# First version of a raw-semaphore AdaLN-style conditioned projection plus top-4 block-gated FFN, with float32r hi/lo split matmuls over 16 batches

A Trainium2 kernel in raw Bass, reviewed for correctness before it was run.

## The reference

~~~python
import numpy as np
import jax
import jax.numpy as jnp
def _softmax(x, axis=-1):
    return jax.nn.softmax(x, axis=axis)
def _gelu(x):
    return jax.nn.gelu(x, approximate=True)
def _silu(x):
    return jax.nn.silu(x)
def _sigmoid(x):
    return jax.nn.sigmoid(x)
def _layernorm(x, axis=-1, eps=1e-05):
    m = jnp.mean(x, axis=axis, keepdims=True)
    v = jnp.var(x, axis=axis, keepdims=True)
    return (x - m) / jnp.sqrt(v + eps)
def _scatter_add(tgt, idx, src, axis=0):
    return tgt.at[idx].add(src)
def _segment_sum(src, seg, n):
    return jax.ops.segment_sum(src, seg, n)
kernel_name = 'mk_adaln_ffn_d1_seqx_r2_b56b73'
def setup_inputs(seed: int=0):
    np.random.seed(seed)
    _w = jnp.asarray
    def _rec_inputs():
        import jax
        import jax.numpy as jnp
        _rk = jax.random.key(seed)
        x = -0.0003929 + 0.9999 * jax.random.normal(jax.random.fold_in(_rk, 1), (16, 512, 512), jnp.float32)
        _lenS = 512 - jax.random.randint(jax.random.fold_in(_rk, 7), (16,), 0, max(1, 512 // 4) + 1, jnp.int32)
        _lenS2 = 512 - jax.random.randint(jax.random.fold_in(_rk, 8), (16,), 0, max(1, 512 // 4) + 1, jnp.int32)
        fside_Bx1x1024x16_0 = 0.00222621 + 0.99962 * jax.random.normal(jax.random.fold_in(_rk, 11), (16, 1, 512, 16), jnp.float32)
        cond_1024 = -0.00745576 + 0.997402 * jax.random.normal(jax.random.fold_in(_rk, 12), (16, 512), jnp.float32)
        return (x, fside_Bx1x1024x16_0, cond_1024)
    x, fside_Bx1x1024x16_0, cond_1024 = _rec_inputs()
    def _L0_cond_setup():
        import jax, jax.numpy as jnp
        import numpy as np
        B, F_, IN, OUT, R = (32, 256, 512, 512, 16)
        key = jax.random.key(seed)
        ks = jax.random.split(key, 6)
        x = jax.random.normal(ks[0], (B, F_, IN), dtype=jnp.float32)
        u = jax.random.normal(ks[1], (B, 1, OUT, R), dtype=jnp.float32)
        v = jax.random.normal(ks[2], (B, 1, IN, R), dtype=jnp.float32)
        b = jax.random.normal(ks[3], (B, 1, OUT), dtype=jnp.float32)
        lim = 1.0 / np.sqrt(IN)
        W = jax.random.uniform(ks[4], (OUT, IN), minval=-lim, maxval=lim, dtype=jnp.float32)
        fc_bias = jax.random.uniform(ks[5], (OUT,), minval=-lim, maxval=lim, dtype=jnp.float32)
        return {'x': x, 'u': u, 'v': v, 'b': b, 'W': W, 'fc_bias': fc_bias}
    _L0_cond_all = _L0_cond_setup()
    _L0_cond_in = {k: v for k, v in _L0_cond_all.items() if k in ('W', 'fc_bias')}
    del _L0_cond_all
    def _L0_ffn_setup():
        import jax, jax.numpy as jnp
        import numpy as np
        N_BLOCKS = 16
        BLOCK = 128
        TOP_K = N_BLOCKS // 4
        key = jax.random.key(seed)
        ks = jax.random.split(key, 7)
        D, H = (512, 2048)
        s = lambda k, shape, scale: jax.random.normal(k, shape, dtype=jnp.float32) * scale
        return {'x': s(ks[0], (4, 2048, D), 1.0), 'w_router': s(ks[1], (D, N_BLOCKS), 0.03), 'b_router': s(ks[2], (N_BLOCKS,), 0.01), 'w1': s(ks[3], (H, D), 0.03), 'b1': s(ks[4], (H,), 0.01), 'w2': s(ks[5], (D, H), 0.03), 'b2': s(ks[6], (D,), 0.01)}
    _L0_ffn_all = _L0_ffn_setup()
    _L0_ffn_in = {k: v for k, v in _L0_ffn_all.items() if k in ('w_router', 'b_router', 'w1', 'b1', 'w2', 'b2')}
    del _L0_ffn_all
    return {'x': x, 'fside_Bx1x1024x16_0': fside_Bx1x1024x16_0, 'cond_1024': cond_1024, 'L0_cond_W': _L0_cond_in['W'], 'L0_cond_fc_bias': _L0_cond_in['fc_bias'], 'L0_ffn_w_router': _L0_ffn_in['w_router'], 'L0_ffn_b_router': _L0_ffn_in['b_router'], 'L0_ffn_w1': _L0_ffn_in['w1'], 'L0_ffn_b1': _L0_ffn_in['b1'], 'L0_ffn_w2': _L0_ffn_in['w2'], 'L0_ffn_b2': _L0_ffn_in['b2']}
def reference(x, fside_Bx1x1024x16_0, cond_1024, L0_cond_W, L0_cond_fc_bias, L0_ffn_w_router, L0_ffn_b_router, L0_ffn_w1, L0_ffn_b1, L0_ffn_w2, L0_ffn_b2):
    import jax
    import jax.numpy as jnp
    def _L0_cond_ref(x, u, v, b, W, fc_bias):
        import jax, jax.numpy as jnp
        import numpy as np
        B, F_, IN, OUT, R = (32, 256, 512, 512, 16)
        inch = x.shape[-1]
        r = v.shape[-1]
        z1 = jnp.einsum('bfi,bir->bfr', x, v[:, 0]) / inch
        z = jnp.einsum('bfr,bor->bfo', z1, u[:, 0]) / r
        y = jnp.einsum('bfi,oi->bfo', x, W) + fc_bias + z + b
        return jax.nn.gelu(y, approximate=False)
    def _L0_ffn_ref(x, w_router, b_router, w1, b1, w2, b2):
        import jax, jax.numpy as jnp
        import numpy as np
        N_BLOCKS = 16
        BLOCK = 128
        TOP_K = N_BLOCKS // 4
        orig_shape = x.shape
        D = orig_shape[-1]
        xf = x.reshape(-1, D)
        prob = jax.nn.softmax(xf @ w_router + b_router, axis=-1)
        _, idx = jax.lax.top_k(prob, TOP_K)
        mask = (idx[:, :, None] == jnp.arange(N_BLOCKS)[None, None, :]).any(axis=1)
        mask = mask.astype(x.dtype)
        w1b = w1.reshape(N_BLOCKS, BLOCK, D)
        b1b = b1.reshape(N_BLOCKS, BLOCK)
        w2b = jnp.transpose(w2.reshape(D, N_BLOCKS, BLOCK), (1, 2, 0))
        h = jax.nn.relu(jnp.einsum('nd,ebd->neb', xf, w1b) + b1b[None])
        y = jnp.einsum('neb,ebd,ne->nd', h, w2b, mask)
        y = y + b2[None, :]
        return y.reshape(orig_shape)
    x = x + _L0_ffn_ref(_L0_cond_ref(x, fside_Bx1x1024x16_0, fside_Bx1x1024x16_0, cond_1024[:, None, :], L0_cond_W, L0_cond_fc_bias), L0_ffn_w_router, L0_ffn_b_router, L0_ffn_w1, L0_ffn_b1, L0_ffn_w2, L0_ffn_b2)
    return x
_drawn_inputs = setup_inputs
def setup_inputs(seed=0):
    import zlib
    import numpy as np
    out = dict(_drawn_inputs(seed))
    spreads = {}
    factors = {'L0_ffn_b1': 8.0, 'L0_ffn_b2': 5.677}
    for name, (base, spread) in spreads.items():
        noise = np.random.default_rng([zlib.crc32(name.encode()), seed]).standard_normal(out[name].shape)
        drawn = base * np.exp(spread * noise) if base else spread * noise
        out[name] = jnp.asarray(drawn.astype(out[name].dtype))
    for name, factor in factors.items():
        out[name] = (out[name] * factor).astype(out[name].dtype)
    return out
~~~

## The kernel

A first version; none has passed the check yet.

The kernel folds the rank-16 term into the projection weight once per batch, then applies exact GELU. It routes each token to 4 of 16 FFN blocks and adds the gated FFN output to the residual. Each float32r operand is held as a high part and a low part, so three matmuls come close to fp32 products and keep the router's choice stable. Loads go through a four-slot staging ring. PE rotates over four working PSUM banks and four accumulator banks, PE, ACT, DVE and SP follow orders derived from `tensor_order()`, and all engines are synchronised by counting semaphores.

~~~python
from contextlib import ExitStack
import concourse.bass as bass
from concourse import mybir
P = 128
NT = 16
D = 512
NE = 16
KC = D // P
NTOK = 512
TOPK = 4
NSTAGE = 4
NBANK = 4
NHB = 3
ALU = mybir.AluOpType
ACT = mybir.ActivationFunctionType
AX = mybir.AxisListType
F32 = mybir.dt.float32
F32R = mybir.dt.float32r
BF16 = mybir.dt.bfloat16
LOWRANK_SCALE = 1.0 / (512 * 16)
KEEP = 3.3895313892515355e38
HI, LO = 0, 1
def tensor_order():
    out = [("we", 0, k) for k in range(KC)] + [("W", 0, c) for c in range(KC)]
    out += [("r", 0), ("lt", 0), ("f1", 0, 0), ("mt", 0), ("f1", 0, 1)]
    for t in range(NT):
        more = t + 1 < NT
        for e in range(12):
            out.append(("f1", t, e + 2))
            if more and 3 <= e + 2 <= 6:
                out.append(("we", t + 1, e - 1))
            out.append(("f2", t, e))
        if more:
            out += [("f1", t, 14), ("f1", t, 15)]
            out += [("W", t + 1, c) for c in range(KC)]
            out += [("f2", t, 12), ("r", t + 1), ("f2", t, 13), ("lt", t + 1), ("f2", t, 14),
                    ("f1", t + 1, 0), ("f2", t, 15), ("mt", t + 1), ("f1", t + 1, 1)]
        else:
            out += [("f1", t, 14), ("f2", t, 12), ("f1", t, 15), ("f2", t, 13), ("f2", t, 14), ("f2", t, 15)]
    return out
def side_order(order):
    out = [("F", 0)]
    for g in order:
        kind, t = g[0], g[1]
        if kind == "f2":
            if g[2] == 15:
                out.append(("y", t))
            continue
        if kind == "f1":
            e = g[2]
            if e == 0:
                continue
            if t == 0 and e + 1 < NE:
                out.append(("ws", e + 1))
            out.append(g)
            if t + 1 < NT:
                if e == 2:
                    out.append(("F", t + 1))
                if 7 <= e <= 10:
                    out.append(("x", t + 1, e - 7))
            if e != 15 or t + 1 == NT:
                out.append(("relu", t, e))
            continue
        if kind == "W" and t == 0 and g[2] == 0:
            out += [("x", 0, k) for k in range(KC)] + [("ws", 0)]
        out.append(g)
        if kind == "W" and g[2] == KC - 1 and t > 0:
            out.append(("relu", t - 1, 15))
        if kind == "r" and t == 0:
            out.append(("ws", 1))
        if kind == "mt":
            out += [("f1", t, 0), ("relu", t, 0)]
    return out
def stage_order(side):
    out = []
    for g in side:
        if g[0] == "F":
            out.append(g)
        elif g[0] == "we":
            out.append(g)
        elif g[0] == "x":
            out.append(g)
        elif g[0] == "ws":
            out += [("ws", g[1], 0), ("ws", g[1], 1)]
        elif g[0] == "y":
            out += [("y", g[1], c) for c in range(KC)]
    return out
def adaln_ffn(nc, xT, fT, condT, wT, fcT, wrT, br, w1T, b1T, w2T, b2T, outT):
    order = tensor_order()
    side = side_order(order)
    stage = stage_order(side)
    slot_of = {g: n for n, g in enumerate(stage)}
    banked = [g for g in order if g[0] != "f2"]
    bank_of = {g: n for n, g in enumerate(banked)}
    with ExitStack() as ctx:
        def sb(name, shape, dt):
            return ctx.enter_context(nc.sbuf_tensor(name, shape, dt))
        def sem(name):
            return ctx.enter_context(nc.semaphore(name))
        w1s = sb("w1s", [P, NE, 2, D], F32R)
        w2s = sb("w2s", [P, NE, 2, D], F32R)
        wls = sb("wls", [P, KC, 2, D], F32R)
        xs = sb("xs", [P, KC, 2, NTOK], F32R)
        gs = sb("gs", [P, KC, 2, NTOK], F32R)
        hs = sb("hs", [P, NHB, 2, NTOK], F32R)
        fa = sb("fa", [P, D], F32R)
        fb = sb("fb", [P, D], F32R)
        wrs = sb("wrs", [P, KC, 2 * NE], F32R)
        stg = sb("stg", [P, NSTAGE, D], F32)
        tv = sb("tv", [P, 2, NTOK], F32)
        tg = sb("tg", [P, 2, NTOK], F32)
        lgT = sb("lgT", [2 * NE, NTOK], F32)
        mrow = sb("mrow", [NE, NTOK], BF16)
        mflat = sb("mflat", [P, 4, NTOK], BF16)
        mbc = sb("mbc", [P, 2, NTOK], BF16)
        idb = sb("idb", [P, P], BF16)
        fold = sb("fold", [2 * NE, NE], F32)
        fcb = sb("fcb", [P, KC], F32)
        cnd = sb("cnd", [P, NT, KC], F32)
        gbias = sb("gbias", [P, NT, KC], F32)
        b1c = sb("b1c", [P, NE], F32)
        b2c = sb("b2c", [P, KC], F32)
        brc = sb("brc", [2 * NE, 1], F32)
        wrf = sb("wrf", [P, KC, NE], F32)
        lmax = sb("lmax", [P, 4], F32)
        lsub = sb("lsub", [P, 4, NE], F32)
        lexp = sb("lexp", [P, 4, NE], F32)
        lsum = sb("lsum", [P, 4], F32)
        lrec = sb("lrec", [P, 4], F32)
        prob = sb("prob", [P, 4, NE + 4], F32)
        top = sb("top", [P, 4, 8], F32)
        rep = sb("rep", [P, 4, NE + 4], F32)
        keep = sb("keep", [P, 4, NE], BF16)
        yb = [ctx.enter_context(nc.psum_tensor(f"yb{c}", [P, NTOK], F32)) for c in range(KC)]
        wb = [ctx.enter_context(nc.psum_tensor(f"wb{c}", [P, NTOK], F32)) for c in range(NBANK)]
        s_ld = [sem(f"s_ld{n}") for n in range(NSTAGE)]
        s_st = [sem(f"s_st{n}") for n in range(NSTAGE)]
        s_cld = sem("s_cld")
        s_z = sem("s_z")
        s_cst = sem("s_cst")
        s_gb = sem("s_gb")
        s_wrh = sem("s_wrh")
        s_wrl = sem("s_wrl")
        p_we, p_W, p_r, p_lt, p_mt = (sem(n) for n in ("p_we", "p_W", "p_r", "p_lt", "p_mt"))
        p_f1, p_f2, p_y = (sem(n) for n in ("p_f1", "p_f2", "p_y"))
        a_fa, a_fb, a_wh, a_xh, a_sh = (sem(n) for n in ("a_fa", "a_fb", "a_wh", "a_xh", "a_sh"))
        a_gel, a_relu, a_exp, a_mrow = (sem(n) for n in ("a_gel", "a_relu", "a_exp", "a_mrow"))
        v_fl, v_wa, v_wl, v_xl, v_sl = (sem(n) for n in ("v_fl", "v_wa", "v_wl", "v_xl", "v_sl"))
        v_gh, v_gl, v_t, v_l, v_lg = (sem(n) for n in ("v_gh", "v_gl", "v_t", "v_l", "v_lg"))
        v_mx, v_sub, v_k, v_keep, v_y = (sem(n) for n in ("v_mx", "v_sub", "v_k", "v_keep", "v_y"))
        g_bc = sem("g_bc")
        d_mask = sem("d_mask")
        def f2_done(t, e):
            if e == 15:
                return p_y, 4 * (t + 1)
            return p_f2, 15 * t + e + 1
        def bank_read(g):
            kind, t = g[0], g[1]
            if kind == "we":
                return v_wa, 4 * t + g[2] + 1
            if kind == "W":
                return a_gel, 4 * t + g[2] + 1
            if kind == "r":
                return v_lg, t + 1
            if kind == "lt":
                return v_sub, t + 1
            if kind == "mt":
                return a_mrow, t + 1
            return v_t, 16 * t + g[2] + 1
        def stage_read(n):
            g = stage[n]
            kind, t = g[0], g[1]
            if kind == "F":
                return v_fl, 3 * (t + 1)
            if kind == "we":
                return v_wl, 4 * t + g[2] + 1
            if kind == "x":
                return v_xl, 4 * t + g[2] + 1
            if kind == "ws":
                return v_sl, 2 * t + g[2] + 1
            return s_st[n % NSTAGE], 16 * len([m for m in range(n % NSTAGE, n + 1, NSTAGE) if stage[m][0] == "y"])
        def bank(g):
            return wb[bank_of[g] % NBANK]
        def piece(g):
            return stg[:, slot_of[g] % NSTAGE, :]
        def piece_in(g):
            n = slot_of[g]
            return s_ld[n % NSTAGE], 16 * (n // NSTAGE + 1)
        def waiter(eng):
            seen = {}
            def wait(pair):
                s, v = pair
                if v > 0 and seen.get(s.name, 0) < v:
                    seen[s.name] = v
                    eng.wait_ge(s, v)
            return wait
        block = ctx.enter_context(nc.Block())
        N_CLD = 7
        @block.sync
        def _(sp):
            wait = waiter(sp)
            def source(g):
                kind = g[0]
                if kind == "F":
                    return fT[g[1]]
                if kind == "we":
                    return wT[g[2]]
                if kind == "ws":
                    return (w1T, w2T)[g[2]][g[1]]
                return xT[g[1], g[2]]
            def load(n):
                if n >= NSTAGE:
                    wait(stage_read(n - NSTAGE))
                sp.dma_start(stg[:, n % NSTAGE, :], source(stage[n])).then_inc(s_ld[n % NSTAGE], 16)
            def store(n):
                _, t, c = stage[n]
                wait((v_y, 4 * t + c + 1))
                sp.dma_start(outT[t, c], stg[:, n % NSTAGE, :]).then_inc(s_st[n % NSTAGE], 16)
            for n in range(len(stage)):
                if n >= NSTAGE and stage[n - NSTAGE][0] == "y":
                    store(n - NSTAGE)
                load(n)
            for n in range(len(stage) - NSTAGE, len(stage)):
                store(n)
            for n in range(NSTAGE):
                mine = len([m for m in range(n, len(stage), NSTAGE) if stage[m][0] == "y"])
                sp.wait_ge(s_st[n], 16 * mine)
        @block.gpsimd
        def _(pool):
            wait = waiter(pool)
            pool.memset(idb[:, :], 0.0).then_inc(s_z, 1)
            pool.memset(fold[:, :], 0.0).then_inc(s_z, 1)
            wait((s_z, 2))
            pool.affine_select(out=idb[:, :], in_=idb[:, :], compare_op=ALU.not_equal, fill=1.0,
                               base=0, pattern=[[-1, P]], channel_multiplier=1).then_inc(s_cst, 1)
            pool.affine_select(out=fold[:, :], in_=fold[:, :], compare_op=ALU.not_equal, fill=1.0,
                               base=0, pattern=[[-1, NE]], channel_multiplier=1).then_inc(s_z, 1)
            wait((s_z, 3))
            pool.affine_select(out=fold[:, :], in_=fold[:, :], compare_op=ALU.not_equal, fill=1.0,
                               base=-NE, pattern=[[-1, NE]], channel_multiplier=1).then_inc(s_cst, 1)
            for i in range(NT * NE):
                t, e = divmod(i, NE)
                wait((d_mask, 64 * (t + 1)))
                if i >= 2:
                    wait((v_t, i - 1))
                q = 32 * (e // 4)
                pool.partition_broadcast(mbc[:, i % 2, :], mflat[q:q + 1, e % 4, :]).then_inc(g_bc, 1)
        @block.scalar
        def _(act):
            wait = waiter(act)
            for dst, src in ((fcb[:, :], fcT), (cnd[:, :, :], condT), (b1c[:, :], b1T), (b2c[:, :], b2T),
                             (wrf[:, :, :], wrT)):
                act.dma_start(dst, src).then_inc(s_cld, 16)
            wait((s_z, 4))
            act.dma_start(brc[0:NE, :], br).then_inc(s_cld, 16)
            wait((s_cld, 96))
            act.activation(wrs[:, :, 0:NE], wrf[:, :, :], ACT.Copy).then_inc(s_wrh, 1)
            for g in side:
                kind, t = g[0], g[1]
                if kind == "F":
                    wait(piece_in(g))
                    wait((p_we, 4 * t))
                    act.activation(fa[:, :], piece(g), ACT.Copy).then_inc(a_fa, 1)
                    act.activation(fb[0:64, :], piece(g)[0:64, :], ACT.Copy).then_inc(a_fb, 1)
                elif kind == "we":
                    wait((v_wa, 4 * t + g[2] + 1))
                    wait((p_W, 4 * t))
                    act.activation(wls[:, g[2], HI, :], piece(g), ACT.Copy).then_inc(a_wh, 1)
                elif kind == "x":
                    wait(piece_in(g))
                    wait((p_W, 4 * t))
                    act.activation(xs[:, g[2], HI, :], piece(g), ACT.Copy).then_inc(a_xh, 1)
                elif kind == "ws":
                    for j, w in enumerate((w1s, w2s)):
                        wait(piece_in(("ws", t, j)))
                        act.activation(w[:, t, HI, :], piece(("ws", t, j)), ACT.Copy).then_inc(a_sh, 1)
                elif kind == "W":
                    n = 4 * t + g[2]
                    wait((s_gb, 1))
                    wait((v_gl, n - 1))
                    wait((p_W, n + 1))
                    act.activation(tg[:, n % 2, :], bank(g)[:, :], ACT.Gelu,
                                   bias=gbias[:, t, g[2]:g[2] + 1]).then_inc(a_gel, 1)
                elif kind == "lt":
                    wait((v_sub, t + 1))
                    act.activation(lexp[:, :, :], lsub[:, :, :], ACT.Exp).then_inc(a_exp, 1)
                elif kind == "mt":
                    wait((p_mt, t + 1))
                    wait((d_mask, 64 * t))
                    act.activation(mrow[:, :], bank(g)[0:NE, :].bitcast(BF16)[:, 0:NTOK], ACT.Copy).then_inc(a_mrow, 1)
                    wait((g_bc, NE * t))
                    wait((a_mrow, t + 1))
                    for j in range(4):
                        act.dma_start(mflat[0:97:32, j, :], mrow[j:13 + j:4, :]).then_inc(d_mask, 16)
                elif kind == "relu":
                    i = NE * t + g[2]
                    wait((v_t, i + 1))
                    if i >= NHB:
                        wait(f2_done(*divmod(i - NHB, NE)))
                    act.activation(hs[:, i % NHB, HI, :], tv[:, i % 2, :], ACT.Relu).then_inc(a_relu, 1)
        @block.vector
        def _(dve):
            wait = waiter(dve)
            chain = [0]
            def step(ins):
                chain[0] += 1
                ins.then_inc(v_k, 1)
                wait((v_k, chain[0]))
            dve.memset(brc[:, :], 0.0).then_inc(s_z, 1)
            step(dve.memset(prob[:, :, :], -1.0))
            wait((s_cld, 96))
            dve.tensor_tensor(gbias[:, :, :], cnd[:, :, :],
                              fcb[:, :].unsqueeze(1).broadcast_to([P, NT, KC]), ALU.add).then_inc(s_gb, 1)
            wait((s_wrh, 1))
            dve.tensor_tensor(wrs[:, :, NE:2 * NE], wrf[:, :, :], wrs[:, :, 0:NE].bitcast(F32),
                              ALU.subtract).then_inc(s_wrl, 1)
            for g in side:
                kind, t = g[0], g[1]
                if kind == "F":
                    src = piece(g)
                    wait(piece_in(g))
                    wait((a_fb, t + 1))
                    dve.tensor_tensor(fb[64:128, :], src[64:128, :], fa[64:128, :].bitcast(F32),
                                      ALU.subtract).then_inc(v_fl, 1)
                    dve.tensor_tensor(fa[32:64, :], src[32:64, :], fa[32:64, :].bitcast(F32),
                                      ALU.subtract).then_inc(v_fl, 1)
                    wait((v_fl, 3 * t + 1))
                    dve.tensor_tensor(fa[96:128, :], src[96:128, :], fa[96:128, :].bitcast(F32),
                                      ALU.subtract).then_inc(v_fl, 1)
                elif kind == "we":
                    n = 4 * t + g[2]
                    wait((p_we, n + 1))
                    wait(piece_in(g))
                    dve.scalar_tensor_tensor(piece(g), bank(g)[:, :], LOWRANK_SCALE, piece(g),
                                             ALU.mult, ALU.add).then_inc(v_wa, 1)
                    wait((a_wh, n + 1))
                    dve.tensor_tensor(wls[:, g[2], LO, :], piece(g), wls[:, g[2], HI, :].bitcast(F32),
                                      ALU.subtract).then_inc(v_wl, 1)
                elif kind == "x":
                    wait((a_xh, 4 * t + g[2] + 1))
                    dve.tensor_tensor(xs[:, g[2], LO, :], piece(g), xs[:, g[2], HI, :].bitcast(F32),
                                      ALU.subtract).then_inc(v_xl, 1)
                elif kind == "ws":
                    for j, w in enumerate((w1s, w2s)):
                        wait((a_sh, 2 * t + j + 1))
                        dve.tensor_tensor(w[:, t, LO, :], piece(("ws", t, j)), w[:, t, HI, :].bitcast(F32),
                                          ALU.subtract).then_inc(v_sl, 1)
                elif kind == "W":
                    n = 4 * t + g[2]
                    wait((a_gel, n + 1))
                    wait((p_f1, NE * t))
                    dve.tensor_copy(gs[:, g[2], HI, :], tg[:, n % 2, :]).then_inc(v_gh, 1)
                    wait((v_gh, n + 1))
                    dve.tensor_tensor(gs[:, g[2], LO, :], tg[:, n % 2, :], gs[:, g[2], HI, :].bitcast(F32),
                                      ALU.subtract).then_inc(v_gl, 1)
                elif kind == "r":
                    wait((p_r, t + 1))
                    dve.tensor_scalar(lgT[:, :], bank(g)[0:2 * NE, :], brc[:, 0:1], None, ALU.add).then_inc(v_lg, 1)
                elif kind == "lt":
                    lg = bank(g)[:, 0:4 * NE].rearrange("p (q e) -> p q e", q=4)
                    wait((p_lt, t + 1))
                    dve.tensor_reduce(lmax[:, :], lg, AX.X, ALU.max).then_inc(v_mx, 1)
                    wait((v_mx, t + 1))
                    dve.tensor_tensor(lsub[:, :, :], lg, lmax[:, :].unsqueeze(2).broadcast_to([P, 4, NE]),
                                      ALU.subtract).then_inc(v_sub, 1)
                    wait((a_exp, t + 1))
                    step(dve.tensor_reduce(lsum[:, :], lexp[:, :, :], AX.X, ALU.add))
                    step(dve.reciprocal(lrec[:, :], lsum[:, :]))
                    step(dve.tensor_tensor(prob[:, :, 0:NE], lexp[:, :, :],
                                           lrec[:, :].unsqueeze(2).broadcast_to([P, 4, NE]), ALU.mult))
                    for q in range(4):
                        last = dve.max(top[:, q, :], prob[:, q, 0:NE])
                        if q < 3:
                            chain[0] += 1
                            last.then_inc(v_k, 1)
                    step(last)
                    step(dve.memset(top[:, :, TOPK:8], -1.0))
                    for q in range(4):
                        last = dve.match_replace(rep[:, q, :], top[:, q, :], prob[:, q, :], -2.0)
                        if q < 3:
                            chain[0] += 1
                            last.then_inc(v_k, 1)
                    step(last)
                    dve.tensor_scalar(keep[:, :, :], rep[:, :, 0:NE], -1.5, KEEP,
                                      ALU.is_lt, ALU.mult).then_inc(v_keep, 1)
                elif kind == "f1":
                    i = NE * t + g[2]
                    wait((p_f1, i + 1))
                    wait((g_bc, i + 1))
                    wait((v_l, i - 1))
                    dve.scalar_tensor_tensor(tv[:, i % 2, :], bank(g)[:, :], b1c[:, g[2]:g[2] + 1],
                                             mbc[:, i % 2, :], ALU.add, ALU.min).then_inc(v_t, 1)
                elif kind == "relu":
                    i = NE * t + g[2]
                    wait((a_relu, i + 1))
                    dve.scalar_tensor_tensor(hs[:, i % NHB, LO, :], tv[:, i % 2, :], 0.0,
                                             hs[:, i % NHB, HI, :].bitcast(F32), ALU.max,
                                             ALU.subtract).then_inc(v_l, 1)
                elif kind == "y":
                    for c in range(KC):
                        src = piece(("y", t, c))
                        wait(piece_in(("y", t, c)))
                        wait((p_y, 4 * t + c + 1))
                        dve.scalar_tensor_tensor(src, yb[c][:, :], b2c[:, c:c + 1], src,
                                                 ALU.add, ALU.add).then_inc(v_y, 1)
        @block.tensor
        def _(pe):
            wait = waiter(pe)
            def split3(out, pairs):
                n = 3 * len(pairs)
                terms = [(w(HI), x(HI)) for w, x in pairs] + [(w(LO), x(HI)) for w, x in pairs]
                terms += [(w(HI), x(LO)) for w, x in pairs]
                for j, (w, x) in enumerate(terms):
                    last = pe.matmul(out, w, x, start=(j == 0), stop=(j == n - 1))
                return last
            for g in order:
                kind, t = g[0], g[1]
                if kind != "f2":
                    n = bank_of[g]
                    if n >= NBANK:
                        wait(bank_read(banked[n - NBANK]))
                    out = bank(g)
                if kind == "we":
                    k = g[2]
                    wait((v_fl, 3 * (t + 1)))
                    wait((a_fb, t + 1))
                    pe.matmul(out[:, :], fa[:, k * P:(k + 1) * P], fb[:, :], start=True, stop=True).then_inc(p_we, 1)
                elif kind == "W":
                    c = g[2]
                    wait((v_wl, 4 * (t + 1)))
                    wait((v_xl, 4 * (t + 1)))
                    split3(out[:, :], [
                        (lambda h, k=k: wls[:, k, h, c * P:(c + 1) * P], lambda h, k=k: xs[:, k, h, :])
                        for k in range(KC)]).then_inc(p_W, 1)
                elif kind == "r":
                    wait((s_wrl, 1))
                    for j in range(2 * KC):
                        h, k = divmod(j, KC)
                        wait((v_gl, 4 * t + k + 1))
                        last = pe.matmul(out[0:2 * NE, :], wrs[:, k, :], gs[:, k, h, :],
                                         start=(j == 0), stop=(j == 2 * KC - 1))
                    last.then_inc(p_r, 1)
                elif kind == "lt":
                    wait((s_cst, 2))
                    wait((v_lg, t + 1))
                    for q in range(4):
                        last = pe.matmul(out[:, q * NE:(q + 1) * NE], lgT[:, q * P:(q + 1) * P], fold[:, :],
                                         start=True, stop=True)
                    last.then_inc(p_lt, 1)
                elif kind == "mt":
                    wait((v_keep, t + 1))
                    for q in range(4):
                        last = pe.transpose(out[0:NE, :].bitcast(BF16)[:, q * P:(q + 1) * P], keep[:, q, :],
                                            idb[:, :])
                    last.then_inc(p_mt, 1)
                elif kind == "f1":
                    e = g[2]
                    wait((v_gl, 4 * (t + 1)))
                    wait((v_sl, 2 * (e + 1)))
                    split3(out[:, :], [
                        (lambda h, k=k: w1s[:, e, h, k * P:(k + 1) * P], lambda h, k=k: gs[:, k, h, :])
                        for k in range(KC)]).then_inc(p_f1, 1)
                else:
                    e = g[2]
                    i = NE * t + e
                    hb = hs[:, i % NHB, :, :]
                    wait((a_relu, i + 1))
                    for c in range(KC):
                        if e == 0:
                            wait((v_y, 4 * (t - 1) + c + 1))
                        wait((v_l, i + 1))
                        for j, (a, b) in enumerate(((HI, HI), (LO, HI), (HI, LO))):
                            last = pe.matmul(yb[c][:, :], w2s[:, e, a, c * P:(c + 1) * P], hb[:, b, :],
                                             start=(e == 0 and j == 0), stop=(e == NE - 1 and j == 2))
                        if e == NE - 1:
                            last.then_inc(p_y, 1)
                    if e < NE - 1:
                        last.then_inc(p_f2, 1)
def kernel(**inputs):
    import numpy as _np
    import concourse.bacc as _bacc
    from concourse import mybir as _mybir
    from concourse.bass_utils import run_bass_kernel_spmd as _run
    a = {k: _np.asarray(v) for k, v in inputs.items()}
    def lay(v):
        return _np.ascontiguousarray(v)
    f = _np.zeros((16, 4, 32, 512), a["fside_Bx1x1024x16_0"].dtype)
    f[:, :, 0:16, :] = a["fside_Bx1x1024x16_0"][:, 0].transpose(0, 2, 1)[:, None]
    arrays = {
        "xT": lay(a["x"].transpose(0, 2, 1).reshape(16, 4, 128, 512)),
        "fT": f.reshape(16, 128, 512),
        "condT": lay(a["cond_1024"].reshape(16, 4, 128).transpose(2, 0, 1)),
        "wT": lay(a["L0_cond_W"].transpose(1, 0).reshape(4, 128, 512)),
        "fcT": lay(a["L0_cond_fc_bias"].reshape(4, 128).transpose(1, 0)),
        "wrT": lay(a["L0_ffn_w_router"].reshape(4, 128, 16).transpose(1, 0, 2)),
        "br": lay(a["L0_ffn_b_router"].reshape(16, 1)),
        "w1T": lay(a["L0_ffn_w1"].reshape(16, 128, 4, 128).transpose(0, 3, 2, 1).reshape(16, 128, 512)),
        "b1T": lay(a["L0_ffn_b1"].reshape(16, 128).transpose(1, 0)),
        "w2T": lay(a["L0_ffn_w2"].transpose(1, 0).reshape(16, 128, 512)),
        "b2T": lay(a["L0_ffn_b2"].reshape(4, 128).transpose(1, 0)),
    }
    nc = _bacc.Bacc("TRN2", target_bir_lowering=False, num_devices=1, dynamic_dma_scratch_size=1024)
    args = [nc.dram_tensor(n, v.shape, _mybir.dt.from_np(v.dtype), kind="ExternalInput").ap()
            for n, v in arrays.items()]
    args.append(nc.dram_tensor("outT", (16, 4, 128, 512), _mybir.dt.float32, kind="ExternalOutput").ap())
    adaln_ffn(nc, *args)
    r = _run(nc, [arrays], core_ids=[0])
    return _np.ascontiguousarray(r.results[0]["outT"].reshape(16, 512, 512).transpose(0, 2, 1))
~~~

## The check

The check is the build for the chip, then a run in the instruction-level simulator with its race detector on. The run must end, and the outputs must be finite and agree with the reference within bounds. The ways it can end:

A. it passes
B. a data race: two accesses to the same memory (SBUF, PSUM or DRAM) that nothing orders, a PSUM bank conflict among them
C. a semaphore race: a wait that different increments can meet, or an increment or clear that is not ordered with a wait and can change what the wait sees
D. deadlock or hang: instructions wait on each other for ever, whether the build finds the cycle, the simulator stops, or the run times out
E. NaN or inf turns up in an output or on the way
F. wrong values: finite, but they differ from the reference by more than the check allows
G. a read of memory that was never written or still holds another tile's data, or an access out of bounds
H. the build refuses the kernel: no space, an operand or instruction that the hardware rules do not allow, or a check of the builder such as low-precision accumulation
I. the chip stops the program with an error

## The review, before the run

**Staging ring.** SP loads in `stage_order(side)`, the order in which ACT and DVE consume. `load(n)` waits `stage_read(n - NSTAGE)`, so SP depends only on earlier items. Each y chunk is stored after `v_y`, and the slot is reused only after `s_st`. Each `s_ld` has one load in flight. Safe.

**PSUM.** Four `yb` and four `wb` tensors of 2 KiB fill the eight banks. `bank_read` names the last reader of each kind: W by `a_gel`, lt by `v_sub`, mt by `a_mrow`, f1 by `v_t`. `f2` at e=0 waits `v_y` for the previous batch. The four `start=True` matmuls of lt write disjoint columns and never accumulate across each other. Safe.

**Deadlock.** The tightest stretch is the batch boundary.
- PE runs W(t+1), f2 12, r, f2 13, lt, f2 14, f1(t+1,0), f2 15, mt.
- ACT's relu(t,15) needs f2 12, which precedes r on PE.
- f1(t+1,0) reuses the bank of W2, so it needs only `a_gel`.
- DVE's y needs f2 15, which precedes mt.
- `p_f2` counts 15 per batch, and e=15 uses `p_y`, as `f2_done` expects.

No cycle found.

**Buffer reuse.**
- `tv` is guarded by `v_l`, `i - 1`, and `tg` by `v_gl`, `n - 1`.
- `hs` waits for f2 of i-3, and `mbc` for `v_t`, `i - 1`.
- `mflat` waits for `g_bc`, `16t`, and `mrow` for `d_mask`, `64t`.
- `wls` and `xs` wait for `p_W`, `4t`, and `gs` for `p_f1`, `16t`.
- DVE reads `fa` after `a_fb` only, while `a_fa` is never waited on. This relies on ACT finishing in order, which is plausible because the Trainium skill's "PSUM — Partial Sum Buffer" page calls that queue strict FIFO.

**Set-up semaphores: the least trusted place.** `s_z` has four increments from two engines:
- Pool's `memset(idb)`
- Pool's `memset(fold)`
- Pool's first `affine_select` on `fold`
- DVE's `dve.memset(brc[:, :], 0.0).then_inc(s_z, 1)`

DVE's increment is ordered against nothing on Pool.

Pool's `wait((s_z, 2))` is meant to cover both Pool memsets. The idb memset plus the brc memset also reach 2 while the fold memset is still open.

`wait((s_z, 3))` is meant to cover the first select on `fold`. Two Pool memsets plus the brc memset reach 3 without that select. The second select then reads and rewrites `fold` with nothing proving that the first has landed.

The DVE memset is 32×1 and is DVE's first instruction, so its early arrival is the likely case. Only ACT's `wait((s_z, 4))` is unambiguous, because it needs all four.

A detector that asks which increments satisfy a wait must object here. If it did not, the remaining report would be a data race on `fold`. Pool's queue order might still give right values.

**Other shared counters.** `s_cld` (6×16 = 96) and `d_mask` (64 per batch) are waited for only at full totals. `s_cst` has two Pool increments and is waited for at 2. The rest are incremented by one engine.

**Space.** The tensors come to about 220.2 KiB per partition. 224 KiB less the 1 KiB scratch leaves 223, so it fits narrowly.

**Layouts.** `w1T`, `w2T`, `wT` and the four zero-padded copies of f match their lhsT uses. `mrow[j:13 + j:4]` to `mflat[0:97:32, j]` agrees with `q = 32 * (e // 4)` and `e % 4`. `partition_broadcast` from partitions 32, 64 and 96 is a mild build risk.

**Numerics.** `KEEP` is the bf16 maximum and stays finite. `min` with 0 followed by relu drops masked blocks. The four -1 sentinels in `prob` absorb the four -1 search values. Only the LO×LO products are dropped, so router flips are unlikely.

**Uninitialised reads.** `brc` is zeroed before the 16-row DMA, and `prob` is filled before use. None found.

A 0.13, B 0.12, C 0.58, D 0.02, E 0.01, F 0.05, G 0.02, H 0.06, I 0.01

Forecast: C.

## The result

The version failed with a semaphore race.

~~~text
SemaphoreRace: Pool (I-667) waits for semaphore $109 s_z >= 2, which can be met by Pool (I-662) (incremented it to 1), Pool (I-663) (incremented it to 2) and also by Pool (I-662) (incremented it to 1), DVE (I-2727) (incremented it to 3): on hardware the wait may pass after either.
~~~

## The repair

A later version passed the same check. Against the failing version:

~~~diff
--- before.py
+++ after.py
@@ -137,6 +137,7 @@
         s_st = [sem(f"s_st{n}") for n in range(NSTAGE)]
         s_cld = sem("s_cld")
         s_z = sem("s_z")
+        s_bz = sem("s_bz")
         s_cst = sem("s_cst")
         s_gb = sem("s_gb")
         s_wrh = sem("s_wrh")
@@ -195,7 +196,6 @@
                     eng.wait_ge(s, v)
             return wait
         block = ctx.enter_context(nc.Block())
-        N_CLD = 7
         @block.sync
         def _(sp):
             wait = waiter(sp)
@@ -251,7 +251,7 @@
             for dst, src in ((fcb[:, :], fcT), (cnd[:, :, :], condT), (b1c[:, :], b1T), (b2c[:, :], b2T),
                              (wrf[:, :, :], wrT)):
                 act.dma_start(dst, src).then_inc(s_cld, 16)
-            wait((s_z, 4))
+            wait((s_bz, 1))
             act.dma_start(brc[0:NE, :], br).then_inc(s_cld, 16)
             wait((s_cld, 96))
             act.activation(wrs[:, :, 0:NE], wrf[:, :, :], ACT.Copy).then_inc(s_wrh, 1)
@@ -306,7 +306,7 @@
                 chain[0] += 1
                 ins.then_inc(v_k, 1)
                 wait((v_k, chain[0]))
-            dve.memset(brc[:, :], 0.0).then_inc(s_z, 1)
+            dve.memset(brc[:, :], 0.0).then_inc(s_bz, 1)
             step(dve.memset(prob[:, :, :], -1.0))
             wait((s_cld, 96))
             dve.tensor_tensor(gbias[:, :, :], cnd[:, :, :],
~~~

## Which parts matter

Each of these was run through the same check:

- only the part of the repair at lines 140 to 140 (from `s_cst = sem("s_cst")`) of the failing version: failed with a semaphore race, as before
- only the part of the repair at lines 198 to 198 (from `N_CLD = 7`) of the failing version: failed with a semaphore race, as before
- the repair without its part at lines 198 to 198 (from `N_CLD = 7`) of the failing version: passed the check
- the repair without its part at lines 254 to 254 (from `wait((s_z, 4))`) of the failing version: deadlocked ("DeadlockException: Deadlock detected! / simulate(): machine quiescent with 19 timeline(s) still parked — deadlock: /   core 0 I-1209: parked on SemWait { wait: SyncWait { sync_type: semaphore, id: 109, ant_name: Some("s_z"), wait_mode: sem_ge_imm, wait_value: Some(4), wait_reg: None }, receive_overhead_ns: 4 }")
- the repair without its part at lines 309 to 309 (from `dve.memset(brc[:, :], 0.0).then_inc(s_z, 1)`) of the failing version: failed with a semaphore race, as before

## Why

`s_z` is one counter with two independent contributors.

- Pool increments it on `pool.memset(idb[:, :], 0.0)`, on `pool.memset(fold[:, :], 0.0)` and on the first `affine_select` over `fold`.
- DVE increments it on `dve.memset(brc[:, :], 0.0).then_inc(s_z, 1)`, its first instruction. Nothing orders that memset against Pool's memsets or selects.

Pool's `wait((s_z, 2))` is meant to say that both Pool memsets are done. A count of 2 does not say which two increments made it. The two Pool memsets reach 2, and so do the `idb` memset and DVE's `brc` memset.

The message lists these two sets. I-662 and I-663 match the only Pool increments in front of that wait, and I-2727 matches DVE's only increment of `s_z`. In the simulated run DVE's increment came third, as "(incremented it to 3)" shows. The report therefore does not need DVE to arrive early; it is enough that nothing forbids it.

The next wait has the same defect by counting. `wait((s_z, 3))` should cover the first select on `fold`. Two Pool memsets and the `brc` memset also make 3. The message names only the wait at 2, so whether the wait at 3 would be reported by itself is not shown.

ACT's `wait((s_z, 4))` was unambiguous. Four increments exist and it needs them all, although ACT only needs the `brc` one before its DMA into `brc[0:NE, :]`.

The repair gives the DVE memset its own semaphore.

- **Line 140 (`s_bz`)** only declares it. Alone it changes no increment, and the race stays. It is needed because the other two lines use the name.
- **Line 309** moves DVE's increment to `s_bz`. This line removes the ambiguity: `s_z` now has three increments, all from Pool. The wait at 2 needs both memsets, since the third increment lies behind it in Pool's program. The wait at 3 needs all three. The repair without this line failed with the semaphore race as before.
- **Line 254** makes ACT wait for `s_bz` at 1. It must accompany line 309. Without it the run deadlocked with I-1209 parked on `s_z` at 4. In code order that wait stands before ACT's `brc` DMA and `wait((s_cld, 96))`. With DVE's increment moved away, `s_z` stops at 3, so no instruction anywhere can release the wait. DVE's own `wait((s_cld, 96))` follows its memset and needs ACT's sixth DMA, so it could not pass either.
- **Line 198** deletes `N_CLD = 7`, which nothing reads. The repair without it passed.

This cures the fault and does not merely silence the check: each wait on `s_z` or `s_bz` can now be met by one set of increments only. No ordering is lost for ACT, which touches neither `idb` nor `fold` there; PE reads them under `wait((s_cst, 2))`.

The evidence does not settle whether the failing version would have computed wrong values, because the semaphore report is all that is shown of its run.

## On a chip

The ambiguous wait can pass early on a chip, as the tool message says, but harm to the values is doubtful and not run. The Trainium skill's "GPSIMD Engine Reference" page warns about a Pool instruction that reads partitions a different core wrote in the preceding one, whereas the code's selects read and write in place the same partitions that the memsets wrote. Reliance on Pool's own order there is an inference from that page and the code; nothing shown measures it.

## The review in hindsight

The review named the cause and chose the right letter. The deciding step was to list every increment of `s_z` by engine and then test each wait value against other subsets: "The idb memset plus the brc memset also reach 2 while the fold memset is still open." That is exactly the second set in the tool's message. It also rightly judged `wait((s_z, 4))` unambiguous, because it needs the full total.

One supporting remark did not hold for the run. "The DVE memset is 32×1 and is DVE's first instruction, so its early arrival is the likely case" was a guess about timing. The message records DVE's increment as the one that took the counter to 3, after both Pool memsets. The verdict did not depend on it; the missing order between DVE and Pool was enough.

## What to carry to other kernels

For each semaphore, list its increments by engine and ask of each wait whether any other reachable subset gives the same count. If two unordered engines increment one semaphore, a wait for less than the total of the increments that can land before it may be met by the wrong work, even if the simulated timing happens to be right. Prefer a semaphore for each producer engine, and still check DMAs that share one, since they finish independently. When an increment moves, revise every wait whose total counted it: the run without the changed ACT wait deadlocked.
